# First-layer epilogue: sigmoid rewritten through tanh, and the epilogue steps moved to new slots in the scalar and vector pipelines

A Trainium2 kernel in raw Bass, reviewed for correctness before it was run.

## The reference

~~~python
import numpy as np
import jax
import jax.numpy as jnp
def _softmax(x, axis=-1):
    return jax.nn.softmax(x, axis=axis)
def _gelu(x):
    return jax.nn.gelu(x, approximate=True)
def _silu(x):
    return jax.nn.silu(x)
def _sigmoid(x):
    return jax.nn.sigmoid(x)
def _layernorm(x, axis=-1, eps=1e-05):
    m = jnp.mean(x, axis=axis, keepdims=True)
    v = jnp.var(x, axis=axis, keepdims=True)
    return (x - m) / jnp.sqrt(v + eps)
def _scatter_add(tgt, idx, src, axis=0):
    return tgt.at[idx].add(src)
def _segment_sum(src, seg, n):
    return jax.ops.segment_sum(src, seg, n)
kernel_name = 'mk_adj_preln_d2_adj_r2_2b9f6e'
def setup_inputs(seed: int=0):
    np.random.seed(seed)
    _w = jnp.asarray
    def _rec_inputs():
        import jax
        import jax.numpy as jnp
        _gk = jax.random.key(seed)
        x = -0.0005963 + 1.001 * jax.random.normal(jax.random.fold_in(_gk, 1), (3327, 256), jnp.float32)
        _a = jax.random.bernoulli(jax.random.fold_in(_gk, 2), 0.00480914, (3327, 3327))
        _a = jnp.logical_or(_a, jnp.swapaxes(_a, -1, -2))
        _a = jnp.logical_or(_a, jnp.eye(3327, dtype=bool))
        _af = _a.astype(jnp.float32)
        adj = _af
        return (x, adj)
    x, adj = _rec_inputs()
    def _L0_gnn_setup():
        import jax, jax.numpy as jnp
        import numpy as np
        N = 3072
        D_IN = 256
        D_OUT = 256
        DENSITY = 0.005
        key = jax.random.key(seed)
        ks = jax.random.split(key, 12)
        x = jax.random.normal(ks[0], (N, D_IN), dtype=jnp.float32)
        adj_a = (jax.random.uniform(ks[1], (N, N)) < DENSITY).astype(jnp.float32)
        adj_b = (jax.random.uniform(ks[2], (N, N)) < DENSITY).astype(jnp.float32)
        W_sa = jax.random.normal(ks[3], (D_IN, D_OUT), dtype=jnp.float32) * (1.414 / np.sqrt(D_IN + D_OUT))
        a_sa = jax.random.normal(ks[4], (1, 2 * D_OUT), dtype=jnp.float32) * (1.414 / np.sqrt(1 + 2 * D_OUT))
        stdv = 1.0 / np.sqrt(D_OUT)
        W_gcnb = jax.random.uniform(ks[5], (D_IN, D_OUT), minval=-stdv, maxval=stdv, dtype=jnp.float32)
        b_gcnb = jax.random.uniform(ks[6], (D_OUT,), minval=-stdv, maxval=stdv, dtype=jnp.float32)
        s = 1.0 / np.sqrt(2 * D_IN)
        Wa = jax.random.uniform(ks[7], (1, 2 * D_IN), minval=-s, maxval=s, dtype=jnp.float32)
        ba = jax.random.uniform(ks[8], (1,), minval=-s, maxval=s, dtype=jnp.float32)
        Wb = jax.random.uniform(ks[9], (1, 2 * D_IN), minval=-s, maxval=s, dtype=jnp.float32)
        bb = jax.random.uniform(ks[10], (1,), minval=-s, maxval=s, dtype=jnp.float32)
        return {'x': x, 'adj_a': adj_a, 'adj_b': adj_b, 'W_sa': W_sa, 'a_sa': a_sa, 'W_gcnb': W_gcnb, 'b_gcnb': b_gcnb, 'Wa': Wa, 'ba': ba, 'Wb': Wb, 'bb': bb}
    _L0_gnn_all = _L0_gnn_setup()
    _L0_gnn_in = {k: v for k, v in _L0_gnn_all.items() if k in ('W_sa', 'a_sa', 'W_gcnb', 'b_gcnb', 'Wa', 'ba', 'Wb', 'bb')}
    del _L0_gnn_all
    def _L1_gnn_setup():
        import jax, jax.numpy as jnp
        import numpy as np
        N = 8192
        D_IN = 256
        D_OUT = 256
        AVG_DEG = 32.0
        key = jax.random.key(seed)
        k1, k2, k3, k4 = jax.random.split(key, 4)
        p = AVG_DEG / N
        adjacency = (jax.random.uniform(k1, (N, N)) < p).astype(jnp.float32)
        adjacency = jnp.maximum(adjacency, adjacency.T)
        node_degree = jnp.sum(adjacency, axis=1, keepdims=True) + 1.0
        x = jax.random.normal(k2, (N, D_IN), dtype=jnp.float32)
        W = jax.random.normal(k3, (D_IN, D_OUT), dtype=jnp.float32) * (1.0 / np.sqrt(D_IN))
        b = jax.random.normal(k4, (D_OUT,), dtype=jnp.float32) * 0.01
        return {'x': x, 'adjacency': adjacency, 'node_degree': node_degree, 'W': W, 'b': b}
    _L1_gnn_all = _L1_gnn_setup()
    _L1_gnn_in = {k: v for k, v in _L1_gnn_all.items() if k in ('W', 'b')}
    del _L1_gnn_all
    return {'x': x, 'adj': adj, 'L0_gnn_W_sa': _L0_gnn_in['W_sa'], 'L0_gnn_a_sa': _L0_gnn_in['a_sa'], 'L0_gnn_W_gcnb': _L0_gnn_in['W_gcnb'], 'L0_gnn_b_gcnb': _L0_gnn_in['b_gcnb'], 'L0_gnn_Wa': _L0_gnn_in['Wa'], 'L0_gnn_ba': _L0_gnn_in['ba'], 'L0_gnn_Wb': _L0_gnn_in['Wb'], 'L0_gnn_bb': _L0_gnn_in['bb'], 'L1_gnn_W': _L1_gnn_in['W'], 'L1_gnn_b': _L1_gnn_in['b']}
def reference(x, adj, L0_gnn_W_sa, L0_gnn_a_sa, L0_gnn_W_gcnb, L0_gnn_b_gcnb, L0_gnn_Wa, L0_gnn_ba, L0_gnn_Wb, L0_gnn_bb, L1_gnn_W, L1_gnn_b):
    import jax
    import jax.numpy as jnp
    def _L0_gnn_ref(x, adj_a, adj_b, W_sa, a_sa, W_gcnb, b_gcnb, Wa, ba, Wb, bb):
        import jax, jax.numpy as jnp
        import numpy as np
        N = 3072
        D_IN = 256
        D_OUT = 256
        DENSITY = 0.005
        type_sum_a = adj_a @ x
        type_sum_b = adj_b @ x
        attn_a = jax.nn.sigmoid(jnp.concatenate([type_sum_a, x], axis=1) @ Wa.T + ba)
        attn_b = jax.nn.sigmoid(jnp.concatenate([type_sum_b, x], axis=1) @ Wb.T + bb)
        h = x @ W_sa
        Hd = h.shape[1]
        s_left = h @ a_sa[0, :Hd]
        s_right = h @ a_sa[0, Hd:]
        scores = s_left[:, None] + s_right[None, :]
        e = jnp.where(adj_a != 0, jnp.exp(-jax.nn.leaky_relu(scores, 0.01)), 0.0)
        attn = e / (jnp.sum(e, axis=1, keepdims=True) + 1e-05)
        x_a = attn @ h
        x_b = adj_b @ (x @ W_gcnb) + b_gcnb
        return jax.nn.sigmoid(attn_a * x_a + attn_b * x_b)
    def _L1_gnn_ref(x, adjacency, node_degree, W, b):
        import jax, jax.numpy as jnp
        import numpy as np
        N = 8192
        D_IN = 256
        D_OUT = 256
        AVG_DEG = 32.0
        n = adjacency.shape[0]
        a_hat = adjacency + jnp.eye(n, dtype=adjacency.dtype)
        dinv = jax.lax.rsqrt(node_degree)
        a_norm = dinv * a_hat * dinv
        pooled = a_norm @ x + x
        return jax.nn.relu(pooled @ W + b)
    deg = jnp.maximum((adj != 0).astype(jnp.float32).sum(-1), 1.0)
    h = jnp.maximum(_layernorm(x, axis=-1), 0.0)
    x = x + _L0_gnn_ref(h, adj, adj, L0_gnn_W_sa, L0_gnn_a_sa, L0_gnn_W_gcnb, L0_gnn_b_gcnb, L0_gnn_Wa, L0_gnn_ba, L0_gnn_Wb, L0_gnn_bb)
    h = jnp.maximum(_layernorm(x, axis=-1), 0.0)
    x = x + _L1_gnn_ref(h, adj, deg[..., None], L1_gnn_W, L1_gnn_b)
    return x
_drawn_inputs = setup_inputs
def setup_inputs(seed=0):
    import zlib
    import numpy as np
    out = dict(_drawn_inputs(seed))
    spreads = {}
    factors = {'L0_gnn_W_sa': 29.143,
     'L0_gnn_a_sa': 60.307,
     'L0_gnn_b_gcnb': 52.572,
     'L0_gnn_Wa': 4.933,
     'L1_gnn_b': 8.0}
    for name, (base, spread) in spreads.items():
        noise = np.random.default_rng([zlib.crc32(name.encode()), seed]).standard_normal(out[name].shape)
        drawn = base * np.exp(spread * noise) if base else spread * noise
        out[name] = jnp.asarray(drawn.astype(out[name].dtype))
    for name, factor in factors.items():
        out[name] = (out[name] * factor).astype(out[name].dtype)
    return out
~~~

## The kernel before

This version passed the check below.

~~~python
from contextlib import ExitStack
import concourse.bass as bass
from concourse import mybir
F32 = mybir.dt.float32
F16 = mybir.dt.float16
BF16 = mybir.dt.bfloat16
U32 = mybir.dt.uint32
ALU = mybir.AluOpType
ACT = mybir.ActivationFunctionType
P = 128
QUAD = 32
LN_EPS = 1e-5
SUM_EPS = 1e-5
SLOPE = 0.01
def gnn_kernel(nc, x, adj, W_sa, a_sa, W_g, b_g, Wa, ba, Wb, bb, W1, b1, out):
    N, D = x.shape
    PAIRS = -(-N // (2 * P))
    TILES = 2 * PAIRS
    QN = TILES * QUAD
    HALVES = D // P
    HW = D + 2
    ones_col = D
    GROUPS = [(0, 4), (4, 8), (8, PAIRS)]
    AGROUPS = [(0, 4), (4, 8), (8, PAIRS)]
    with ExitStack() as ctx:
        def sb(name, shape, dt=F32):
            return ctx.enter_context(nc.sbuf_tensor(name, shape, dt))
        def ps(name):
            return ctx.enter_context(nc.psum_tensor(name, [P, 512], F32))
        def sem(name):
            return ctx.enter_context(nc.semaphore(name))
        adjT_store = nc.dram_tensor("adjT_store", [PAIRS, P, PAIRS * 256], U32, kind="Internal").ap()
        xs = sb("xs", [P, TILES, D])
        h1 = [sb(f"h1_{l}", [P, TILES, HW], F16) for l in range(2)]
        h2 = [sb(f"h2_{l}", [P, TILES, D], F16) for l in range(2)]
        stage = sb("stage", [P, 2, 4, QN], BF16)
        adjT = sb("adjT", [P, PAIRS, 2, P, 2], BF16)
        Z = sb("Z", [P, PAIRS, 2, 2 * P])
        E2 = sb("E2", [P, PAIRS, 2, 2 * P], BF16)
        sl = sb("sl", [P, TILES * P])
        slp = sb("slp", [P, 2 * P])
        srw = sb("srw", [P, TILES, 4])
        sr99 = sb("sr99", [P, TILES])
        vr = sb("vr", [P, TILES])
        el = sb("el", [P, TILES])
        mv = sb("mv", [P, 2, 2, 2])
        bst = sb("bst", [P, 2, 2, 6])
        ve = sb("ve", [P, 2, 2])
        rstd = sb("rstd", [P, 2, 2])
        nmr = sb("nmr", [P, 2, 2])
        mhalf = sb("mhalf", [P, 2])
        lneps = sb("lneps", [P, 2])
        hf = sb("hf", [P, 2, 2, D])
        hT = sb("hT", [P, 2, HALVES, 2 * P])
        ident = sb("ident", [P, P])
        wsa = sb("wsa", [P, HALVES, D])
        wg = sb("wg", [P, HALVES, HW])
        w1 = sb("w1", [P, HALVES, D])
        w4 = sb("w4", [P, HALVES, 4])
        wlrep = sb("wlrep", [P, HALVES, P])
        ones = sb("ones", [P, P])
        arep = sb("arep", [P, 2 * D])
        prod = sb("prod", [P, D])
        bias4 = sb("bias4", [P, 2, 4])
        bgrep = sb("bgrep", [P, D])
        b1rep = sb("b1rep", [P, D])
        Th = sb("Th", [P, 2, HW])
        AE = sb("AE", [P, 2, D])
        TTa = sb("TTa", [P, 2, HALVES, P])
        TTe = sb("TTe", [P, 2, HALVES, P])
        degm = sb("degm", [P, 2])
        dr = sb("dr", [P, TILES])
        drp = sb("drp", [P, 2])
        ssum = sb("ssum", [P, 2])
        rs = sb("rs", [P, 2])
        zg = sb("zg", [P, 2, 2])
        eg = sb("eg", [P, 2, 2])
        eg1 = sb("eg1", [P, 2, 2])
        gate = sb("gate", [P, 2, 2])
        ub = sb("ub", [P, 2, D])
        wm = sb("wm", [P, 2, D])
        wx = sb("wx", [P, 2, D])
        hp = sb("hp", [P, 2, D])
        osb = sb("osb", [P, 2, D])
        accE = [ps("accE0"), ps("accE1")]
        accA = [ps("accA0"), ps("accA1")]
        tp = ps("tp")
        dB = [ps("dB0"), ps("dB1")]
        dA = ps("dA")
        x_in = [sem(f"x_in{g}") for g in range(len(GROUPS))]
        w_in = sem("w_in")
        pads = sem("pads")
        consts = sem("consts")
        id0 = sem("id0")
        wprep = sem("wprep")
        wchain = sem("wchain")
        stats = [sem(f"stats_{l}") for l in range(2)]
        bnr = [sem(f"bnr_{l}") for l in range(2)]
        vplus = [sem(f"vplus_{l}") for l in range(2)]
        rstd_ok = [sem(f"rstd_ok_{l}") for l in range(2)]
        nmr_ok = [sem(f"nmr_ok_{l}") for l in range(2)]
        hf_ok = [sem(f"hf_ok_{l}") for l in range(2)]
        h1_ok = [sem(f"h1_ok_{l}") for l in range(2)]
        h2_ok = sem("h2_ok")
        hT_ps = sem("hT_ps")
        hT_ok = sem("hT_ok")
        proj = sem("proj")
        srw_ok = sem("srw_ok")
        sl_ok = sem("sl_ok")
        adj_in = sem("adj_in")
        tr_done = sem("tr_done")
        stored = sem("stored")
        a_done = sem("a_done")
        slp_ok = sem("slp_ok")
        vr_ok = sem("vr_ok")
        sr99_ok = sem("sr99_ok")
        pl_ok = sem("pl_ok")
        exp_ok = sem("exp_ok")
        mask_ok = sem("mask_ok")
        e2_ok = sem("e2_ok")
        unit_done = sem("unit_done")
        th_ok = sem("th_ok")
        deg_c = sem("deg_c")
        deg_ok = sem("deg_ok")
        tp_w = sem("tp_w")
        tp_ev = sem("tp_ev")
        db_ok = sem("db_ok")
        da_ok = sem("da_ok")
        rs_c = sem("rs_c")
        rs_ok = sem("rs_ok")
        ae_ok = sem("ae_ok")
        zg_ok = sem("zg_ok")
        eg_ok = sem("eg_ok")
        gate_c = sem("gate_c")
        gate_ok = sem("gate_ok")
        ub_ok = sem("ub_ok")
        wm_c = sem("wm_c")
        wm_ok = sem("wm_ok")
        wx_ok = sem("wx_ok")
        x1_c = sem("x1_c")
        x1_ok = sem("x1_ok")
        adj_ld = [sem(f"adj_ld{g}") for g in range(len(AGROUPS))]
        grp_done = [sem(f"grp_done{g}") for g in range(len(AGROUPS))]
        hp_ok = sem("hp_ok")
        pt_c = sem("pt_c")
        pool_ok = sem("pool_ok")
        drp_ok = sem("drp_ok")
        l1t_w = sem("l1t_w")
        l1t_ev = sem("l1t_ev")
        l1d_ok = sem("l1d_ok")
        ob_c = sem("ob_c")
        o_ok = sem("o_ok")
        o_out = sem("o_out")
        N_WDMA = 14
        block = ctx.enter_context(nc.Block())
        @block.sync
        def _(sp):
            sp.wait_ge(pads, 2)
            for g, (u0, u1) in enumerate(GROUPS):
                for b in range(4):
                    full = u1 if (b < 3 or u1 < PAIRS) else PAIRS - 1
                    src = bass.AP(x.tensor, (QN * b + 64 * u0) * D,
                                  [[2 * D, QUAD], [64 * D, full - u0], [1, 2 * D]])
                    dst = xs[32 * b:32 * b + 32, 2 * u0:2 * full, :].rearrange("p (u v) d -> p u (v d)", v=2)
                    sp.dma_start(dst, src).then_inc(x_in[g], 16)
                    if full < u1:
                        r0 = QN * b + 64 * full
                        src = bass.AP(x.tensor, r0 * D, [[2 * D, QUAD - 1], [1, 2 * D]])
                        dst = xs[96:96 + QUAD - 1, 2 * full:2 * u1, :].rearrange("p v d -> p (v d)")
                        sp.dma_start(dst, src).then_inc(x_in[g], 16)
                        src = bass.AP(x.tensor, (N - 1) * D, [[D, 1], [1, D]])
                        sp.dma_start(xs[P - 1:P, 2 * full, :], src).then_inc(x_in[g], 16)
            with sp.Fori(0, PAIRS) as q:
                sp.wait_ge(tr_done, q + 1)
                sp.dma_start(adjT_store[bass.ds(q, 1)].rearrange("a p n -> p (a n)"),
                             adjT[:].rearrange("p u e i v -> p (u e i v)").bitcast(U32)).then_inc(stored, 16)
            sp.wait_ge(stored, 16 * PAIRS)
            def load_pair(q):
                for g, (u0, u1) in enumerate(AGROUPS):
                    yield g, (adjT[:, u0:u1].rearrange("p u e i v -> p (u e i v)").bitcast(U32),
                              adjT_store[bass.ds(q, 1), :, 256 * u0:256 * u1].rearrange("a p n -> p (a n)"))
            sp.wait_ge(mask_ok, PAIRS * PAIRS)
            sp.wait_ge(a_done, TILES)
            for g, (dst, src) in load_pair(0):
                sp.dma_start(dst, src).then_inc(adj_ld[g], 16)
            with sp.Fori(0, PAIRS - 1) as q:
                for g, (dst, src) in load_pair(q + 1):
                    sp.wait_ge(grp_done[g], q + 1)
                    sp.dma_start(dst, src).then_inc(adj_ld[g], 16)
        @block.gpsimd
        def _(pool):
            pool.memset(ident[:], 0.0).then_inc(id0, 1)
            pool.memset(ones[:], 1.0).then_inc(consts, 1)
            pool.memset(mhalf[:], -0.5).then_inc(consts, 1)
            pool.memset(lneps[:], LN_EPS).then_inc(consts, 1)
            for l in range(2):
                pool.memset(h1[l][:, :, ones_col:HW], 1.0).then_inc(consts, 1)
            pool.wait_ge(id0, 1)
            pool.affine_select(out=ident[:], in_=ident[:], compare_op=ALU.not_equal, fill=1.0, base=0,
                               pattern=[[-1, P]], channel_multiplier=1).then_inc(consts, 1)
            def load_adj(q, last=False):
                n = 0
                for b in range(4):
                    w = QN if b < 3 else QN - 1
                    for e in range(2):
                        short = last and e == 1
                        base = q * (64 * N) + (e * N + QN * b)
                        dst = stage[32 * b:32 * b + 32, e]
                        src = bass.AP(adj.tensor, base, [[2 * N, QUAD], [QN * N, 3 if short else 4], [1, w]])
                        pool.dma_start(dst[:, 0:3 if short else 4, 0:w], src).then_inc(adj_in, 16)
                        n += 1
                        if short:
                            src = bass.AP(adj.tensor, base + 3 * QN * N, [[2 * N, QUAD - 1], [1, w]])
                            pool.dma_start(dst[0:QUAD - 1, 3, 0:w], src).then_inc(adj_in, 16)
                            n += 1
                return n
            def inv_std(i, par, l):
                pool.wait_ge(stats[l], i + 1)
                pool.tensor_tensor(ve[:, par], mv[:, par, :, 1], lneps[:], ALU.add).then_inc(vplus[l], 1)
                pool.wait_ge(vplus[l], i + 1)
                if l:
                    pool.wait_ge(h2_ok, PAIRS + i)
                elif i >= 2:
                    pool.wait_ge(hf_ok[0], 2 * (i - 1))
                pool.tensor_tensor(rstd[:, par], ve[:, par], mhalf[:], ALU.pow).then_inc(rstd_ok[l], 1)
            def first_part(i, par, l, dst):
                pool.wait_ge(hf_ok[l], 2 * i + 2)
                pool.tensor_copy(dst, hf[:, par]).then_inc(h1_ok[l], 1)
            def later_h(q):
                inv_std(q, 0, 1)
                first_part(q, 0, 1, h1[1][:, bass.ds(2 * q, 2), 0:D])
            pool.wait_ge(pads, 1)
            load_adj(0)
            pool.wait_ge(consts, 6)
            for i in range(PAIRS + 2):
                if i < PAIRS:
                    inv_std(i, i % 2, 0)
                if i >= 2:
                    first_part(i - 2, i % 2, 0, h1[0][:, 2 * (i - 2):2 * (i - 1), 0:D])
            pool.wait_ge(tr_done, 1)
            load_adj(1)
            with pool.Fori(0, PAIRS - 3) as q:
                pool.wait_ge(tr_done, q + 2)
                load_adj(q + 2)
                later_h(q)
            pool.wait_ge(tr_done, PAIRS - 1)
            pool.memset(stage[:, 1, 3, :], 0.0).then_inc(pads, 1)
            pool.wait_ge(pads, 3)
            load_adj(PAIRS - 1, last=True)
            later_h(PAIRS - 3)
            later_h(PAIRS - 2)
            later_h(PAIRS - 1)
            def self_h(q):
                pool.tensor_tensor(hp[:], h1[1][:, bass.ds(2 * q, 2), 0:D], h2[1][:, bass.ds(2 * q, 2), :],
                                   ALU.add).then_inc(hp_ok, 1)
            pool.wait_ge(h2_ok, 2 * PAIRS)
            self_h(0)
            with pool.Fori(0, PAIRS - 1) as q:
                pool.wait_ge(pool_ok, 2 * q + 2)
                self_h(q + 1)
        @block.scalar
        def _(act):
            def wdma(dst, src, scattered=False):
                act.dma_start(dst, src, allow_slow_non_contiguous=scattered).then_inc(w_in, 16)
            rep = lambda t, off, n: bass.AP(t.tensor, off, [[0, P], [1, n]])
            wdma(wsa[:], W_sa.rearrange("(h p) o -> p h o", p=P))
            wdma(arep[:], rep(a_sa, 0, 2 * D))
            for k, w in enumerate((Wa, Wb)):
                wdma(w4[:, :, 1 + k], w[0, D:2 * D].rearrange("(h p) -> p h", p=P), True)
                wdma(wg[:, :, D + k], w[0, 0:D].rearrange("(h p) -> p h", p=P), True)
            wdma(wg[:, :, 0:D], W_g.rearrange("(h p) o -> p h o", p=P))
            wdma(bgrep[:], rep(b_g, 0, D))
            for e in range(2):
                wdma(bias4[:, e, 1:2], rep(ba, 0, 1))
                wdma(bias4[:, e, 2:3], rep(bb, 0, 1))
            wdma(w1[:], W1.rearrange("(h p) o -> p h o", p=P))
            wdma(b1rep[:], rep(b1, 0, D))
            def norm(i, par, l, src):
                if l:
                    act.wait_ge(hT_ps, PAIRS)
                act.wait_ge(nmr_ok[l], i + 1)
                for e in range(2):
                    act.activation(hf[:, par, e], src[:, e], ACT.Relu, bias=nmr[:, par, e:e + 1],
                                   scale=rstd[:, par, e:e + 1]).then_inc(hf_ok[l], 1)
            for i in range(PAIRS + 2):
                if i < PAIRS:
                    act.wait_ge(x_in[[g for g, (a, b) in enumerate(GROUPS) if a <= i < b][0]],
                                16 * (4 if i < GROUPS[-1][0] else 6))
                    if i >= 2:
                        act.wait_ge(h2_ok, i - 1)
                        act.wait_ge(hT_ps, i - 1)
                    norm(i, i % 2, 0, xs[:, 2 * i:2 * i + 2])
                j = i - 1
                if 0 <= j < PAIRS:
                    act.wait_ge(hT_ps, j + 1)
                    if j >= 2:
                        act.wait_ge(proj, 2 * (j - 1))
                    act.activation(hT[:, j % 2], [tp, dA][j % 2][:].rearrange("p (h n) -> p h n", h=HALVES),
                                   ACT.Copy).then_inc(hT_ok, 1)
                j = i - 2
                if 0 <= j < PAIRS:
                    act.wait_ge(proj, 2 * j + 2)
                    act.activation(sl[:, 2 * P * j:2 * P * (j + 1)], dB[j % 2][:, 0:2 * P],
                                   ACT.Copy).then_inc(sl_ok, 1)
            act.wait_ge(sl_ok, PAIRS)
            act.wait_ge(srw_ok, PAIRS)
            act.activation(vr[:], srw[:, :, 0], ACT.Exp, scale=-SLOPE).then_inc(vr_ok, 1)
            act.activation(el[:], srw[:, :, 3], ACT.Exp, scale=SLOPE).then_inc(vr_ok, 1)
            act.wait_ge(sr99_ok, 1)
            def leaky(m, u, fresh):
                if not fresh:
                    act.wait_ge(unit_done, (m - 1) * PAIRS + (u + 1))
                for v in range(2):
                    t = 2 * u + v
                    ins = act.activation(Z[:, u, v], slp[:], ACT.Relu, bias=sr99[:, t:t + 1], scale=1.0 - SLOPE)
                ins.then_inc(pl_ok, 1)
            def expo(m, u):
                act.wait_ge(pl_ok, m * PAIRS + (u + 1))
                act.activation(Z[:, u], Z[:, u], ACT.Exp, scale=-1.0).then_inc(exp_ok, 1)
            def sums_out(m):
                for e in range(2):
                    act.wait_ge(a_done, 2 * m + (e + 1))
                    if e == 0:
                        act.wait_ge(deg_ok, m)
                        act.wait_ge(tp_w, 2 * m)
                    act.activation(Th[:, e, 0:D + 1], accA[e][:, 0:D + 1], ACT.Copy).then_inc(th_ok, 1)
            def turned_a(m):
                act.wait_ge(tp_w, 2 * m + 1)
                act.wait_ge(db_ok, m)
                act.activation(TTa[:].rearrange("p e h i -> p (e h i)"), tp[:], ACT.Copy).then_inc(tp_ev, 1)
            def attn_out(q):
                act.wait_ge(rs_ok, q + 1)
                for e in range(2):
                    act.activation(AE[:, e], accE[e][:, 0:D], ACT.Copy, scale=rs[:, e:e + 1]).then_inc(ae_ok, 1)
            def turned_e(q):
                act.wait_ge(tp_w, 2 * q + 2)
                act.activation(TTe[:].rearrange("p e h i -> p (e h i)"), tp[:], ACT.Copy).then_inc(tp_ev, 1)
            def gate_exp(q):
                act.wait_ge(zg_ok, q + 1)
                act.activation(eg[:], zg[:], ACT.Exp, scale=-1.0).then_inc(eg_ok, 1)
            def gated_b(q):
                act.wait_ge(gate_ok, q + 1)
                act.wait_ge(db_ok, q + 1)
                for e in range(2):
                    act.activation(ub[:, e], dB[e][:, 0:D], ACT.Copy, scale=gate[:, e, 1:2]).then_inc(ub_ok, 1)
            def sigm_exp(q):
                act.wait_ge(wm_ok, 2 * q + 2)
                act.activation(wx[:], wm[:], ACT.Exp, scale=-1.0).then_inc(wx_ok, 1)
            def norm_later(q):
                act.wait_ge(x1_ok, q + 1)
                act.wait_ge(h2_ok, PAIRS + q)
                norm(q, 0, 1, xs[:, bass.ds(2 * q, 2)])
            def layer0(m, q):
                act.activation(slp[:], sl[:, bass.ds(m * (2 * P), 2 * P)], ACT.Copy).then_inc(slp_ok, 1)
                act.wait_ge(slp_ok, m + 1)
                for u in range(PAIRS + 1):
                    if u < PAIRS:
                        leaky(m, u, q is None)
                    if u >= 1:
                        expo(m, u - 1)
                    if q is not None:
                        if u == 1:
                            attn_out(q)
                        if u == 2:
                            gate_exp(q)
                        if u == 4:
                            turned_e(q)
                        if u == 5:
                            gated_b(q)
                        if u == 8:
                            sigm_exp(q)
                        if u == 11:
                            norm_later(q)
                    if u == 9:
                        sums_out(m)
                    if u == 12:
                        turned_a(m)
            layer0(0, None)
            with act.Fori(0, PAIRS - 1) as q:
                layer0(q + 1, q)
            last = PAIRS - 1
            attn_out(last)
            gate_exp(last)
            turned_e(last)
            gated_b(last)
            sigm_exp(last)
            norm_later(last)
            def turned_p(q):
                act.wait_ge(l1t_w, q + 1)
                act.activation(TTa[:].rearrange("p e h i -> p (e h i)"), tp[:], ACT.Copy).then_inc(l1t_ev, 1)
            def store_out(q, rows=QUAD):
                for b in range(4):
                    k = rows if b == 3 else QUAD
                    dst = bass.AP(out.tensor, (QN * b) * D + q * (64 * D), [[2 * D, k], [1, 2 * D]])
                    act.dma_start(dst, osb[32 * b:32 * b + k].rearrange("p e d -> p (e d)")).then_inc(o_out, 16)
            turned_p(0)
            with act.Fori(0, PAIRS - 1) as q:
                act.wait_ge(o_ok, q + 1)
                store_out(q)
                turned_p(q + 1)
            act.wait_ge(o_ok, PAIRS)
            store_out(PAIRS - 1, QUAD - 1)
            dst = bass.AP(out.tensor, (N - 1) * D, [[D, 1], [1, D]])
            act.dma_start(dst, osb[P - 1:P, 0, :]).then_inc(o_out, 16)
            act.wait_ge(o_out, 64 * PAIRS + 16)
        @block.tensor
        def _(pe):
            def transposes(dst, src):
                for e in range(2):
                    for h in range(HALVES):
                        ins = pe.transpose(dst[:, (e * HALVES + h) * P:(e * HALVES + h + 1) * P],
                                           src[:, e, h * P:(h + 1) * P], ident[:])
                return ins
            def adj_tile(u, v, e, l, first, last):
                w = adjT[:, u, e, :, v]
                t = 2 * u + v
                pe.matmul(accA[e][:, 0:D + 1], w, h1[l][:, t, 0:D + 1], start=first, stop=False)
                return pe.matmul(accA[e][:, 0:D], w, h2[l][:, t, :], start=False, stop=last)
            pe.wait_ge(consts, 6)
            for i in range(PAIRS + 3):
                if i < PAIRS:
                    pe.wait_ge(hf_ok[0], 2 * i + 2)
                    if i >= 2:
                        pe.wait_ge(hT_ok, i - 1)
                    dst = [tp, dA][i % 2]
                    for h in range(HALVES):
                        for e in range(2):
                            ins = pe.transpose(dst[:, (2 * h + e) * P:(2 * h + e + 1) * P],
                                               hf[:, i % 2, e, h * P:(h + 1) * P], ident[:])
                    ins.then_inc(hT_ps, 1)
                j = i - 1
                if 0 <= j < PAIRS:
                    if j == 0:
                        pe.wait_ge(wprep, 1)
                    pe.wait_ge(hT_ok, j + 1)
                    if j >= 2:
                        pe.wait_ge(srw_ok, j - 1)
                        pe.wait_ge(sl_ok, j - 1)
                    for e in range(2):
                        for h in range(HALVES):
                            ins = pe.matmul(accE[j % 2][:, 4 * e:4 * e + 4], hT[:, j % 2, h, e * P:(e + 1) * P],
                                            w4[:, h, :], start=(h == 0), stop=(h == HALVES - 1))
                    ins.then_inc(proj, 1)
                    for h in range(HALVES):
                        ins = pe.matmul(dB[j % 2][:, 0:2 * P], wlrep[:, h, :], hT[:, j % 2, h, :],
                                        start=(h == 0), stop=(h == HALVES - 1))
                    ins.then_inc(proj, 1)
                j = i - 3
                if 0 <= j < PAIRS:
                    if j == 0:
                        pe.wait_ge(tr_done, 1)
                    pe.wait_ge(h1_ok[0], j + 1)
                    pe.wait_ge(h2_ok, j + 1)
                    for v in range(2):
                        for e in range(2):
                            last = j == PAIRS - 1 and v == 1
                            ins = adj_tile(j, v, e, 0, j == 0 and v == 0, last)
                            if last:
                                ins.then_inc(a_done, 1)
            def adj_part(m, e):
                if e == 0:
                    pe.wait_ge(tr_done, m + 1)
                pe.wait_ge(th_ok, 2 * m + (e - 1))
                for u in range(PAIRS):
                    for v in range(2):
                        t = 2 * u + v
                        ins = adj_tile(u, v, e, 0, t == 0, t == TILES - 1)
                ins.then_inc(a_done, 1)
            def unit(m, u):
                pe.wait_ge(e2_ok, m * PAIRS + (u + 1))
                for v in range(2):
                    t = 2 * u + v
                    for e in range(2):
                        zhi = Z[:, u, v, e * P:(e + 1) * P].bitcast(BF16).rearrange("p (i w) -> p i w", w=2)[:, :, 1]
                        zlo = E2[:, u, v, e * P:(e + 1) * P]
                        pe.matmul(accE[e][:, 0:D + 1], zhi, h1[0][:, t, 0:D + 1], start=(t == 0), stop=False)
                        pe.matmul(accE[e][:, 0:D], zhi, h2[0][:, t, :], start=False, stop=False)
                        ins = pe.matmul(accE[e][:, 0:D + 1], zlo, h1[0][:, t, 0:D + 1], start=False,
                                        stop=(t == TILES - 1))
                ins.then_inc(unit_done, 1)
            def turn_a(m):
                pe.wait_ge(th_ok, 2 * m + 2)
                pe.wait_ge(tp_ev, 2 * m)
                transposes(tp, Th).then_inc(tp_w, 1)
            def dense_b(m):
                pe.wait_ge(tp_ev, 2 * m + 1)
                pe.wait_ge(ub_ok, 2 * m)
                for e in range(2):
                    for h in range(HALVES):
                        ins = pe.matmul(dB[e][:, 0:HW], TTa[:, e, h, :], wg[:, h, :], start=(h == 0),
                                        stop=(h == HALVES - 1))
                ins.then_inc(db_ok, 1)
            def turn_e(q):
                pe.wait_ge(ae_ok, 2 * q + 2)
                pe.wait_ge(tp_ev, 2 * q + 1)
                transposes(tp, AE).then_inc(tp_w, 1)
            def dense_a(q):
                pe.wait_ge(tp_ev, 2 * q + 2)
                pe.wait_ge(h2_ok, PAIRS + q)
                for e in range(2):
                    for h in range(HALVES):
                        ins = pe.matmul(dA[:, e * D:(e + 1) * D], TTe[:, e, h, :], wsa[:, h, :],
                                        start=(h == 0), stop=(h == HALVES - 1))
                ins.then_inc(da_ok, 1)
            def layer0(m, q):
                if q is not None:
                    adj_part(m, 0)
                    turn_e(q)
                    adj_part(m, 1)
                    dense_a(q)
                for u in range(PAIRS):
                    unit(m, u)
                    if u == 9:
                        turn_a(m)
                dense_b(m)
            pe.wait_ge(w_in, 16 * N_WDMA)
            pe.wait_ge(srw_ok, PAIRS)
            pe.wait_ge(sl_ok, PAIRS)
            layer0(0, None)
            with pe.Fori(0, PAIRS - 1) as q:
                layer0(q + 1, q)
            turn_e(PAIRS - 1)
            dense_a(PAIRS - 1)
            def group(m, g):
                pe.wait_ge(adj_ld[g], 16 * m + 16)
                u0, u1 = AGROUPS[g]
                pe.wait_ge(h2_ok, PAIRS + u1)
                pe.wait_ge(h1_ok[1], u1)
                for u in range(u0, u1):
                    for v in range(2):
                        for e in range(2):
                            t = 2 * u + v
                            ins = adj_tile(u, v, e, 1, t == 0, t == TILES - 1)
                ins.then_inc(grp_done[g], 1)
            def turn_p(q):
                pe.wait_ge(pool_ok, 2 * q + 2)
                transposes(tp, AE).then_inc(l1t_w, 1)
            def dense_p(q):
                pe.wait_ge(l1t_ev, q + 1)
                for e in range(2):
                    for h in range(HALVES):
                        ins = pe.matmul(dA[:, e * D:(e + 1) * D], TTa[:, e, h, :], w1[:, h, :],
                                        start=(h == 0), stop=(h == HALVES - 1))
                ins.then_inc(l1d_ok, 1)
            pe.wait_ge(th_ok, TILES)
            for g in range(3):
                group(0, g)
            def layer1(q, first=False):
                pe.wait_ge(pool_ok, 2 * q + 2)
                group(q + 1, 0)
                turn_p(q)
                group(q + 1, 1)
                group(q + 1, 2)
                if not first:
                    pe.wait_ge(o_ok, q)
                dense_p(q)
            layer1(0, True)
            with pe.Fori(1, PAIRS - 1) as q:
                layer1(q)
            turn_p(PAIRS - 1)
            pe.wait_ge(o_ok, PAIRS - 1)
            dense_p(PAIRS - 1)
        @block.vector
        def _(dve):
            dve.memset(stage[96:P, :, :, QN - 1:QN], 0.0).then_inc(pads, 1)
            dve.memset(xs[96:P, TILES - 1, :], 0.0).then_inc(pads, 1)
            dve.memset(bias4[:, :, 0:1], 0.0)
            dve.memset(bias4[:, :, 3:4], 0.0).then_inc(wchain, 1)
            def pair_stats(i, par, l, src):
                if l:
                    dve.wait_ge(nmr_ok[0], PAIRS)
                    dve.wait_ge(x1_ok, i + 1)
                for e in range(2):
                    ins = dve.bn_stats(bst[:, par, e], src[:, e])
                ins.then_inc(bnr[l], 1)
                if l:
                    dve.wait_ge(nmr_ok[0], PAIRS)
                dve.wait_ge(bnr[l], i + 1)
                for e in range(2):
                    ins = dve.bn_aggr(mv[:, par, e], bst[:, par, e])
                ins.then_inc(stats[l], 1)
            def pair_nmr(i, par, l):
                dve.wait_ge(rstd_ok[l], i + 1)
                dve.scalar_tensor_tensor(out=nmr[:, par], in0=mv[:, par, :, 0], scalar=-1.0, in1=rstd[:, par],
                                         op0=ALU.mult, op1=ALU.mult).then_inc(nmr_ok[l], 1)
            def second_part(i, par, l, first, dst):
                dve.wait_ge(h1_ok[l], i + 1)
                dve.tensor_tensor(dst, hf[:, par], first, ALU.subtract).then_inc(h2_ok, 1)
            def turn_adj():
                for e in range(2):
                    src = stage[:, e].bitcast(U32).rearrange("p b (u r) -> p b u r", r=QUAD)
                    dst = adjT[:, :, e].rearrange("p u (b c) v -> p b u (c v)", b=4).bitcast(U32)
                    ins = dve.transpose(dst, src)
                ins.then_inc(tr_done, 1)
            def weights():
                dve.wait_ge(w_in, 16 * N_WDMA)
                n = 1
                for h in range(HALVES):
                    for k, dst in enumerate((w4[:, h, 3:4], w4[:, h, 0:1])):
                        dve.tensor_tensor_reduce(out=prod[:], in0=wsa[:, h, :], in1=arep[:, k * D:(k + 1) * D],
                                                 scale=1.0, scalar=0.0, op0=ALU.mult, op1=ALU.add,
                                                 accum_out=dst).then_inc(wchain, 1)
                        n += 1
                        dve.wait_ge(wchain, n)
                dve.wait_ge(consts, 6)
                for h in range(HALVES):
                    ins = dve.tensor_scalar(wlrep[:, h, :], ones[:], w4[:, h, 3:4], None, ALU.mult)
                ins.then_inc(wprep, 1)
            for i in range(PAIRS + 4):
                if i < PAIRS:
                    g = [g for g, (a, b) in enumerate(GROUPS) if a <= i < b][0]
                    dve.wait_ge(x_in[g], 16 * (4 if g < len(GROUPS) - 1 else 6))
                    if i >= 2:
                        dve.wait_ge(nmr_ok[0], i - 1)
                    pair_stats(i, i % 2, 0, xs[:, 2 * i:2 * i + 2])
                if i == 0:
                    weights()
                j = i - 1
                if 0 <= j < PAIRS:
                    if j >= 2:
                        dve.wait_ge(hf_ok[0], 2 * (j - 1))
                    pair_nmr(j, j % 2, 0)
                j = i - 2
                if 0 <= j < PAIRS:
                    second_part(j, j % 2, 0, h1[0][:, 2 * j:2 * j + 2, 0:D], h2[0][:, 2 * j:2 * j + 2])
                if i == 2:
                    dve.wait_ge(adj_in, 16 * 8)
                    turn_adj()
                j = i - 4
                if 0 <= j < PAIRS:
                    dve.wait_ge(proj, 2 * j + 1)
                    dve.tensor_tensor(srw[:, 2 * j:2 * j + 2, :],
                                      accE[j % 2][:, 0:8].rearrange("p (e k) -> p e k", k=4), bias4[:],
                                      ALU.add).then_inc(srw_ok, 1)
            dve.wait_ge(srw_ok, PAIRS)
            dve.tensor_scalar(sr99[:], srw[:, :, 0], 1.0 - SLOPE, None, ALU.mult).then_inc(sr99_ok, 1)
            dve.wait_ge(vr_ok, 2)
            def mask(m, u):
                dve.wait_ge(exp_ok, m * PAIRS + (u + 1))
                for v in range(2):
                    t = 2 * u + v
                    ins = dve.scalar_tensor_tensor(out=Z[:, u, v], in0=adjT[:, u, :, :, v].rearrange("p e i -> p (e i)"),
                                                   scalar=vr[:, t:t + 1], in1=Z[:, u, v], op0=ALU.mult, op1=ALU.mult)
                ins.then_inc(mask_ok, 1)
            def split(m, u):
                dve.wait_ge(mask_ok, m * PAIRS + (u + 1))
                hi = Z[:, u].bitcast(BF16).rearrange("p v (i w) -> p v i w", w=2)[:, :, :, 1]
                dve.tensor_tensor(E2[:, u], Z[:, u], hi, ALU.subtract).then_inc(e2_ok, 1)
            def degrees(m):
                dve.wait_ge(th_ok, 2 * m + 2)
                dve.tensor_scalar(degm[:], Th[:, :, ones_col], 1.0, None, ALU.max).then_inc(deg_c, 1)
                dve.wait_ge(deg_c, m + 1)
                dve.reciprocal(dr[:, bass.ds(2 * m, 2)], degm[:]).then_inc(deg_ok, 1)
            def row_sums(q):
                dve.wait_ge(unit_done, q * PAIRS + PAIRS)
                for e in range(2):
                    ins = dve.scalar_tensor_tensor(out=ssum[:, e:e + 1], in0=el[:, bass.ds(2 * q + e, 1)],
                                                   scalar=SUM_EPS, in1=accE[e][:, ones_col:ones_col + 1],
                                                   op0=ALU.mult, op1=ALU.add)
                ins.then_inc(rs_c, 1)
                dve.wait_ge(rs_c, q + 1)
                dve.reciprocal(rs[:], ssum[:]).then_inc(rs_ok, 1)
            def gate_args(q):
                dve.wait_ge(db_ok, q + 1)
                for e in range(2):
                    ins = dve.tensor_tensor(zg[:, e:e + 1], dB[e][:, D:HW].rearrange("p (a k) -> p a k", a=1),
                                            srw[:, bass.ds(2 * q + e, 1), 1:3], ALU.add)
                ins.then_inc(zg_ok, 1)
            def gates(q):
                dve.wait_ge(eg_ok, q + 1)
                dve.tensor_scalar(eg1[:], eg[:], 1.0, None, ALU.add).then_inc(gate_c, 1)
                dve.wait_ge(gate_c, q + 1)
                dve.reciprocal(gate[:], eg1[:]).then_inc(gate_ok, 1)
            def mix(q):
                dve.wait_ge(ub_ok, 2 * q + 2)
                dve.wait_ge(da_ok, q + 1)
                for e in range(2):
                    dve.scalar_tensor_tensor(out=wm[:, e], in0=bgrep[:], scalar=gate[:, e, 1:2], in1=ub[:, e],
                                             op0=ALU.mult, op1=ALU.add).then_inc(wm_c, 1)
                for e in range(2):
                    dve.wait_ge(wm_c, 2 * q + (e + 1))
                    dve.scalar_tensor_tensor(out=wm[:, e], in0=dA[:, e * D:(e + 1) * D],
                                             scalar=gate[:, e, 0:1], in1=wm[:, e], op0=ALU.mult,
                                             op1=ALU.add).then_inc(wm_ok, 1)
            def residual(q):
                dve.wait_ge(h2_ok, PAIRS + q)
                dve.wait_ge(wx_ok, q + 1)
                dve.tensor_scalar(wm[:], wx[:], 1.0, None, ALU.add).then_inc(x1_c, 1)
                dve.wait_ge(x1_c, 2 * q + 1)
                dve.reciprocal(wx[:], wm[:]).then_inc(x1_c, 1)
                dve.wait_ge(x1_c, 2 * q + 2)
                dve.tensor_tensor(xs[:, bass.ds(2 * q, 2)], xs[:, bass.ds(2 * q, 2)], wx[:],
                                  ALU.add).then_inc(x1_ok, 1)
                pair_stats(q, 0, 1, xs[:, bass.ds(2 * q, 2)])
            def later_second(q):
                second_part(q, 0, 1, h1[1][:, bass.ds(2 * q, 2), 0:D], h2[1][:, bass.ds(2 * q, 2)])
            def layer0(m, q, adj_count):
                if q is not None:
                    dve.wait_ge(adj_in, adj_count)
                    dve.wait_ge(a_done, 2 * m)
                    dve.wait_ge(stored, 16 * m)
                    dve.wait_ge(mask_ok, m * PAIRS)
                    turn_adj()
                    row_sums(q)
                for u in range(PAIRS + 1):
                    if u < PAIRS:
                        mask(m, u)
                    if u >= 1:
                        split(m, u - 1)
                    if q is not None:
                        if u == 0:
                            gate_args(q)
                        if u == 2:
                            gates(q)
                        if u == 6:
                            mix(q)
                        if u == 8:
                            residual(q)
                        if u == 10:
                            pair_nmr(q, 0, 1)
                        if u == 12:
                            later_second(q)
                    if u == 11:
                        degrees(m)
            layer0(0, None, 0)
            with dve.Fori(0, PAIRS - 2) as q:
                layer0(q + 1, q, q * 128 + 256)
            layer0(PAIRS - 1, PAIRS - 2, 128 * PAIRS + 64)
            last = PAIRS - 1
            row_sums(last)
            gate_args(last)
            gates(last)
            mix(last)
            residual(last)
            pair_nmr(last, 0, 1)
            later_second(last)
            def pooled(m):
                dve.wait_ge(grp_done[-1], m + 1)
                dve.wait_ge(hp_ok, m + 1)
                dve.tensor_copy(drp[:], dr[:, bass.ds(2 * m, 2)]).then_inc(drp_ok, 1)
                for e in range(2):
                    dve.tensor_tensor(wm[:, e], accA[e][:, 0:D], hp[:, e], ALU.add).then_inc(pt_c, 1)
                dve.wait_ge(drp_ok, m + 1)
                for e in range(2):
                    dve.wait_ge(pt_c, 2 * m + (e + 1))
                    dve.scalar_tensor_tensor(out=AE[:, e], in0=wm[:, e], scalar=drp[:, e:e + 1], in1=hp[:, e],
                                             op0=ALU.mult, op1=ALU.add).then_inc(pool_ok, 1)
            def output(q, first=False):
                dve.wait_ge(l1d_ok, q + 1)
                dve.tensor_tensor(wx[:], dA[:].rearrange("p (e d) -> p e d", e=2),
                                  bass.AP(b1rep[:].tensor, 0, [[D, P], [0, 2], [1, D]]), ALU.add).then_inc(ob_c, 1)
                dve.wait_ge(ob_c, q + 1)
                if not first:
                    dve.wait_ge(o_out, 64 * q)
                dve.scalar_tensor_tensor(out=osb[:], in0=wx[:], scalar=0.0, in1=xs[:, bass.ds(2 * q, 2)],
                                         op0=ALU.max, op1=ALU.add).then_inc(o_ok, 1)
            pooled(0)
            dve.wait_ge(l1t_w, 1)
            pooled(1)
            output(0, True)
            with dve.Fori(1, PAIRS - 1) as q:
                dve.wait_ge(l1t_w, q + 1)
                pooled(q + 1)
                output(q)
            output(PAIRS - 1)
_INS = ['x', 'adj', 'L0_gnn_W_sa', 'L0_gnn_a_sa', 'L0_gnn_W_gcnb', 'L0_gnn_b_gcnb', 'L0_gnn_Wa', 'L0_gnn_ba',
        'L0_gnn_Wb', 'L0_gnn_bb', 'L1_gnn_W', 'L1_gnn_b']
def kernel(**inputs):
    import numpy as _np
    import concourse.bacc as _bacc
    from concourse import mybir as _mybir
    from concourse.bass_utils import run_bass_kernel_spmd as _run
    nc = _bacc.Bacc("TRN2", target_bir_lowering=False, num_devices=1)
    arrays, args = {}, []
    for name in _INS:
        a = _np.ascontiguousarray(inputs[name])
        arrays[f"in_{name}_dram"] = a
        args.append(nc.dram_tensor(f"in_{name}_dram", a.shape, _mybir.dt.from_np(a.dtype), kind="ExternalInput").ap())
    shape = inputs['x'].shape
    args.append(nc.dram_tensor("out_0_dram", shape, _mybir.dt.float32, kind="ExternalOutput").ap())
    gnn_kernel(nc, *args)
    r = _run(nc, [arrays], core_ids=[0])
    return r.results[0]["out_0_dram"]
~~~

## The change

The output sigmoid of the first layer becomes 0.5·tanh(z/2) + 0.5. This replaces the exp, add and reciprocal sequence with one Tanh activation and one two-operation `tensor_scalar`, saving a full-width reciprocal and one semaphore round trip per pair. The epilogue steps of pair q, which are threaded through the unit loop of pair q+1, are also moved to later values of `u`. The aim is that each step finds its input ready and neither the scalar nor the vector queue stalls.

~~~diff
--- before.py
+++ after.py
@@ -342,11 +342,11 @@
                 act.wait_ge(gate_ok, q + 1)
                 act.wait_ge(db_ok, q + 1)
                 for e in range(2):
                     act.activation(ub[:, e], dB[e][:, 0:D], ACT.Copy, scale=gate[:, e, 1:2]).then_inc(ub_ok, 1)
-            def sigm_exp(q):
+            def half_tanh(q):
                 act.wait_ge(wm_ok, 2 * q + 2)
-                act.activation(wx[:], wm[:], ACT.Exp, scale=-1.0).then_inc(wx_ok, 1)
+                act.activation(wx[:], wm[:], ACT.Tanh, scale=0.5).then_inc(wx_ok, 1)
             def norm_later(q):
                 act.wait_ge(x1_ok, q + 1)
                 act.wait_ge(h2_ok, PAIRS + q)
                 norm(q, 0, 1, xs[:, bass.ds(2 * q, 2)])
@@ -358,19 +358,18 @@
                         leaky(m, u, q is None)
                     if u >= 1:
                         expo(m, u - 1)
                     if q is not None:
-                        if u == 1:
+                        if u == 3:
+                            gate_exp(q)
                             attn_out(q)
-                        if u == 2:
-                            gate_exp(q)
-                        if u == 4:
-                            turned_e(q)
                         if u == 5:
                             gated_b(q)
-                        if u == 8:
-                            sigm_exp(q)
-                        if u == 11:
+                        if u == 7:
+                            turned_e(q)
+                        if u == 10:
+                            half_tanh(q)
+                        if u == 13:
                             norm_later(q)
                     if u == 9:
                         sums_out(m)
                     if u == 12:
@@ -382,9 +381,9 @@
             attn_out(last)
             gate_exp(last)
             turned_e(last)
             gated_b(last)
-            sigm_exp(last)
+            half_tanh(last)
             norm_later(last)
             def turned_p(q):
                 act.wait_ge(l1t_w, q + 1)
                 act.activation(TTa[:].rearrange("p e h i -> p (e h i)"), tp[:], ACT.Copy).then_inc(l1t_ev, 1)
@@ -684,13 +683,11 @@
                                              op1=ALU.add).then_inc(wm_ok, 1)
             def residual(q):
                 dve.wait_ge(h2_ok, PAIRS + q)
                 dve.wait_ge(wx_ok, q + 1)
-                dve.tensor_scalar(wm[:], wx[:], 1.0, None, ALU.add).then_inc(x1_c, 1)
-                dve.wait_ge(x1_c, 2 * q + 1)
-                dve.reciprocal(wx[:], wm[:]).then_inc(x1_c, 1)
-                dve.wait_ge(x1_c, 2 * q + 2)
-                dve.tensor_tensor(xs[:, bass.ds(2 * q, 2)], xs[:, bass.ds(2 * q, 2)], wx[:],
+                dve.tensor_scalar(wm[:], wx[:], 0.5, 0.5, ALU.mult, ALU.add).then_inc(x1_c, 1)
+                dve.wait_ge(x1_c, q + 1)
+                dve.tensor_tensor(xs[:, bass.ds(2 * q, 2)], xs[:, bass.ds(2 * q, 2)], wm[:],
                                   ALU.add).then_inc(x1_ok, 1)
                 pair_stats(q, 0, 1, xs[:, bass.ds(2 * q, 2)])
             def later_second(q):
                 second_part(q, 0, 1, h1[1][:, bass.ds(2 * q, 2), 0:D], h2[1][:, bass.ds(2 * q, 2)])
@@ -709,17 +706,17 @@
                         split(m, u - 1)
                     if q is not None:
                         if u == 0:
                             gate_args(q)
-                        if u == 2:
+                        if u == 3:
                             gates(q)
-                        if u == 6:
+                        if u == 8:
                             mix(q)
-                        if u == 8:
+                        if u == 11:
                             residual(q)
-                        if u == 10:
+                        if u == 12:
                             pair_nmr(q, 0, 1)
-                        if u == 12:
+                        if u == 13:
                             later_second(q)
                     if u == 11:
                         degrees(m)
             layer0(0, None, 0)
~~~

## The check

The check is the build for the chip, then a run in the instruction-level simulator with its race detector on. The run must end, and the outputs must be finite and agree with the reference within bounds. The ways it can end:

A. it passes
B. a data race: two accesses to the same memory (SBUF, PSUM or DRAM) that nothing orders, a PSUM bank conflict among them
C. a semaphore race: a wait that different increments can meet, or an increment or clear that is not ordered with a wait and can change what the wait sees
D. deadlock or hang: instructions wait on each other for ever, whether the build finds the cycle, the simulator stops, or the run times out
E. NaN or inf turns up in an output or on the way
F. wrong values: finite, but they differ from the reference by more than the check allows
G. a read of memory that was never written or still holds another tile's data, or an access out of bounds
H. the build refuses the kernel: no space, an operand or instruction that the hardware rules do not allow, or a check of the builder such as low-precision accumulation
I. the chip stops the program with an error

## The review, before the run

Constants: N = 3327 gives PAIRS = 13, TILES = 26 and u = 0..13 in `layer0`, with m = q + 1 in the loops.

**Deadlock from the new slots (highest risk).** DVE at step u first runs `mask(m, u)`, which needs `expo(m, u)`, and ACT runs that at its own step u+1. Each handoff was traced.
- `gate_exp` (ACT u=3) needs `gate_args` (DVE u=0), which needs `expo(m,0)` at ACT u=1. `attn_out` needs `row_sums`, which precedes all masks. Safe.
- `gates` (DVE u=3) needs `expo(m,3)` at ACT u=4 and `eg_ok` from ACT u=3. `gated_b` (ACT u=5) consumes it. Safe.
- `turned_e` (ACT u=7) needs PE `turn_e`, which waits on `ae_ok` (ACT u=3) and on `tp_ev >= 2q+1`, met by the previous `turned_a`. PE `dense_a` and all of `unit(m, *)` now wait for ACT u=7. Up to there ACT waits only on units of m-1 (`(m - 1) * PAIRS + (u + 1)`), so no cycle forms. Z and E2 have a slot for each of the 13 units.
- `sums_out` (ACT u=9) needs both `adj_part` calls, which PE issues before `dense_a`. Safe.
- `mix` (DVE u=8) needs `expo(m,8)` at ACT u=9, `ub_ok` from u=5, and `da_ok` after u=7. `half_tanh` (ACT u=10) follows. Safe.
- `turned_a` (ACT u=12) needs PE `turn_a` after unit 9, hence `split(m,9)` at DVE u=10. That precedes `residual` at u=11. Safe.
- `residual` (DVE u=11) needs `expo(m,11)`, issued at ACT u=12 before `turned_a`, and `wx_ok` from u=10. Safe.
- `pair_nmr` (DVE u=12) needs `expo(m,12)` at ACT u=13. That is written above `norm_later(q)` in the same step, so `nmr_ok[1]` can arrive. This is the tightest pairing.
- `later_second` (DVE u=13) needs Pool `first_part`, which needs `norm_later`. For q up to 10, Pool reaches `later_h(q)` after `tr_done >= q+2`, signalled at the start of this DVE trip.

**Semaphore counts.** `x1_c` now gets one increment per pair instead of two, and its only wait is `dve.wait_ge(x1_c, q + 1)`. After the last pair 13 increments meet a wait for 13. `tp_ev` still alternates `turned_a(m)` = 2m+1 and `turned_e(m)` = 2m+2, matching `turn_e`, `dense_a`, `turn_a` and `dense_b`. Each moved semaphore still has one incrementing engine.

**wm and wx reuse.** `residual` overwrites `wm` only after `wx_ok`, so ACT has finished reading it. The add into `xs` reads `wm` after the `x1_c` wait. `pair_stats` then waits for `x1_ok` before any later write of `wm`. `half_tanh(q+1)` overwrites `wx` only after `wm_ok` of `mix(q+1)`, which DVE issues after waiting for `x1_c`. In the second layer, the first `pooled` and `output` take over both buffers behind the same waits.

**Other buffers.** `hf[:, 0]` is rewritten only after `h2_ok >= PAIRS + q`. `nmr` is ordered through `h1_ok[1]` and `hf_ok[1]`. `gate` and `ub` are ordered by `ub_ok`, `wm_ok` and `wx_ok`.

**PSUM.** `accE` is read by `row_sums`, then by `attn_out` behind `rs_ok`, and PE restarts it after `ae_ok`. `dB` is read by `gate_args`, then `gated_b`, and rewritten after `ub_ok`. `dA` is guarded by `h2_ok` and `tp` by `tp_ev`. All eight banks stay as before.

**Numerics and legality.** sigmoid(z) = 0.5·tanh(z/2) + 0.5 matches `scale=0.5` and `0.5, 0.5, ALU.mult, ALU.add`. Large arguments saturate to 0 or 1 without overflow. The Trainium skill's page "ScalarE: Activation LUTs" puts tanh in the same set as exp and gives it the tighter error budget. Shapes are [128, 2, 256] fp32 throughout. The two-operation positional form of `tensor_scalar` is new in this kernel but follows the existing argument order.

**Epilogue.** ACT and DVE keep the former relative order after the loops, with the renamed `half_tanh(last)` in place.

Least trust: the u=12 and u=13 handoff among `pair_nmr`, `norm_later` and `later_second`. The trace above closes it.

Chances: A 93%, B 2%, C 1%, D 2%, E 0.3%, F 0.7%, G 0.3%, H 0.5%, I 0.2%.

Forecast: A.

## The result

The version passed the check.

## An earlier try

An earlier version of this change deadlocked:

~~~text
DeadlockException: Deadlock detected!
simulate(): machine quiescent with 27 timeline(s) still parked — deadlock:
  core 0 I-1492: parked on DeviceAcquire { device: Engine { engine: PE, component: WAIT_STAGE }, role: OTHER, parts: DeviceParts { mask: 65535, mode: 0 } }
  core 0 I-1492: parked on SemWait { wait: SyncWait { sync_type: semaphore, id: 123, ant_name: Some("h2_ok"), wait_mode: sem_ge_reg, wait_value: None, wait_reg: Some("PE_tmp_1489") }, receive_overhead_ns: 29 }
  core 0 I-1493: parked on DeviceAcquire { device: Engine { engine: PE, component: WAIT_STAGE }, role: OTHER, parts: DeviceParts { mask: 65535, mode: 0 } }
  core 0 I-1494: parked on DeviceAcquire { device: Engine { engine: PE, component: WAIT_STAGE }, role: OTHER, parts: DeviceParts { mask: 65535, mode: 0 } }
  core 0 I-1495: parked on DeviceAcquire { device: Engine { engine: PE, component: WAIT_STAGE }, role: OTHER, parts: DeviceParts { mask: 65535, mode: 0 } }
  core 0 I-2513: parked on SemWait { wait: SyncWait { sync_type: semaphore, id: 147, ant_name: Some("da_ok"), wait_mode: sem_ge_reg, wait_value: None, wait_reg: Some("DVE_tmp_2395") }, receive_overhead_ns: 7 }
[cut]
~~~

From that version to this one:

~~~diff
--- before.py
+++ after.py
@@ -715,6 +715,8 @@
                             residual(q)
                         if u == 12:
                             pair_nmr(q, 0, 1)
+                        if u == 13:
+                            later_second(q)
                     if u == 11:
                         degrees(m)
             layer0(0, None, 0)
~~~

## Which parts matter

Each of these was run through the same check:

- the change without its part at lines 688 to 692 (from `dve.tensor_scalar(wm[:], wx[:], 1.0, None, ALU.add).then_inc(x1_c, 1)`) of the kernel before: produced NaN or inf ("NonfiniteError: wx has 112 nonfinite elements, 0.1708984375%")

## Why

**What was run.** The full change passed. Two neighbouring versions failed, and each shows what one part of the change holds up.

**`later_second` and `h2_ok`.** The first normalisation, before the unit loops, leaves `h2_ok` at 13. After that, each `later_second(q)` adds one through `second_part`. In the passing version DVE issues it at the end of trip q, under `if u == 13:`.

The next trip depends on that increment. PE waits in `dense_a` with `pe.wait_ge(h2_ok, PAIRS + q)`, which is 13 for q = 0 and 14 for q = 1.

The earlier try had no `later_second` inside `layer0`. In DVE order the only call left was `later_second(last)`, after the loops and therefore behind every looped `mix`.
- PE passed `dense_a(0)` at 13 and stopped in `dense_a(1)` at 14.
- DVE reached `mix(1)` and stopped at `dve.wait_ge(da_ok, q + 1)`. That wait needed 2, and `da_ok` stood at 1.
- PE waited for an increment that no instruction ahead of DVE's stop would give. DVE waited for PE.

The printed report shows these two waits: PE on `h2_ok` and DVE on `da_ok`. PE's value is held in a register, which fits `dense_a`, because the `h2_ok` waits in `group` are constants. The trip numbers come from counting the code. The other printed lines are PE instructions parked for the wait stage, and the rest of the parked timelines are cut.

**The sigmoid tail.** `half_tanh` writes tanh(z/2) into `wx`, and `dve.tensor_scalar(wm[:], wx[:], 0.5, 0.5, ALU.mult, ALU.add)` turns it into the sigmoid. With tanh at exactly −1 this gives 0.

With the old tail kept, the code computes 1/(1 + tanh). That is the wrong function, and it divides by zero where tanh is −1. The run reported "wx has 112 nonfinite elements, 0.1708984375%". Since `wx` has 128·2·256 = 65536 elements, the share matches one buffer. The Tanh itself cannot be the source, because the same activation is in the passing version. So saturated arguments do occur, and the new tail handles them.

**`x1_c`.** There is now one increment per pair, and the wait is `dve.wait_ge(x1_c, q + 1)`. Had `2 * q + 2` been kept with a single increment, DVE would have hung in its first `residual`, at 1 against 2 (not run).

**The slots.** At each step u up to 12 DVE begins with `mask(m, u)`. This needs `expo(m, u)`, which ACT issues at its own step u + 1, before that step's epilogue calls. An ACT call that needs DVE work from such a step u must therefore sit at u + 1 or later.
- `mix` at 8 feeds `half_tanh` at 10, so there is one step to spare.
- `pair_nmr` at 12 feeds `norm_later` at 13, with nothing to spare. With `norm_later` at 12, ACT would stop on `nmr_ok` with `expo(m, 12)` behind it, and DVE would stop before that in `mask(m, 12)` (not run).
- `turned_e` at 7 precedes `half_tanh` at 10. `mix` needs `dense_a`, and `dense_a` needs `turned_e`. The reverse order on ACT would close a cycle (not run).

**`wm` and `wx` used again.** `residual` writes `wm` after `dve.wait_ge(wx_ok, q + 1)`, when ACT has read it. The next `mix` writes `wm` after `pair_stats` has waited on `x1_ok`. The next `half_tanh` writes `wx` after `wm_ok`, which follows the `x1_c` wait in DVE order.

**Not settled.** No run moves a slot by one step, and none shows whether the new slots save time.

## On a chip

No chip run is shown. The simulator pass leaves open how closely the chip's Tanh table follows the simulator's, and whether alternating Exp and Tanh costs table loads. The Trainium skill's page "ScalarE: Activation LUTs" lists both functions in one set and gives tanh a budget of 4 ULP, which speaks for both but measures neither in this kernel.

## The review in hindsight

The forecast was right. What decided it was pairing every DVE step u with `expo` at ACT step u + 1 and checking each moved call against that rule. This led to `pair_nmr` at 12 and `norm_later` at 13, the pair with no step to spare. "Large arguments saturate to 0 or 1 without overflow" was also the right point: the run with the old tail shows that saturation really occurs.

There is one gap. For `later_second` the review listed what the call needs, but did not count its increment against the waits of the next trip. It says "`dA` is guarded by `h2_ok`", "`hf[:, 0]` is rewritten only after `h2_ok >= PAIRS + q`" and "Each moved semaphore still has one incrementing engine". None of these checks that `h2_ok` reaches 13 + q for `pe.wait_ge(h2_ok, PAIRS + q)` over two trips. That count is the one the earlier try failed, in its second looped trip. In the version reviewed the count holds, so the conclusion stands.

## What to carry to other kernels

When steps of a software pipeline are moved between slots, check each moved call in both directions: what it waits for, and which wait in the next trip needs its increment. Count at least two trips. The earlier try got through its first looped trip and stopped in the second, because one call had been taken out and not put back.

When a sigmoid is rewritten through tanh, change the activation and its tail together. The old 1/(1 + y) tail met y = −1 and produced non-finite values.
